# A change to a kernel

A Trainium2 kernel in raw Bass. Each change is traced through the code before it is run; then its result is given, and at the end why.

## The inputs

From the reference program:

~~~python
kernel_name = 'mk_seq_preln_d2_jaxref_r8_327f8a'
~~~

The reference program's inputs, by name, type and shape:

~~~text
L0_attn_h: float32 [4, 1024, 128]
L0_attn_W0: float32 [128, 384]
L0_attn_W1: float32 [128, 384]
L0_ffn_router_w: float32 [128, 8]
L0_ffn_router_b: float32 [8]
L0_ffn_W1: float32 [8, 128, 512]
L0_ffn_b1: float32 [8, 512]
L0_ffn_W2: float32 [8, 512, 128]
L0_ffn_b2: float32 [8, 128]
L1_attn_rms1_w: float32 [128]
L1_attn_rms2_w: float32 [128]
L1_attn_in_proj_w: float32 [512, 128]
L1_attn_conv_w: float32 [256, 4]
L1_attn_conv_b: float32 [256]
L1_attn_x_proj_w: float32 [40, 256]
L1_attn_dt_proj_w: float32 [256, 8]
L1_attn_dt_proj_b: float32 [256]
L1_attn_A_log: float32 [256, 16]
L1_attn_D_skip: float32 [256]
L1_attn_out_proj_w: float32 [128, 256]
L1_attn_fc1_w: float32 [256, 128]
L1_attn_fc1_b: float32 [256]
L1_attn_fc2_w: float32 [256, 256]
L1_attn_fc2_b: float32 [256]
L1_attn_fc3_w: float32 [128, 256]
L1_attn_fc3_b: float32 [128]
L1_ffn_wqkv: float32 [2, 128, 1536]
L1_ffn_q_scale: float32 [2, 64]
L1_ffn_k_scale: float32 [2, 64]
L1_ffn_wo: float32 [2, 512, 128]
L1_ffn_ln_g: float32 [2, 128]
L1_ffn_ln_b: float32 [2, 128]
L1_ffn_w1: float32 [2, 128, 682]
L1_ffn_b1: float32 [2, 682]
L1_ffn_w2: float32 [2, 341, 128]
L1_ffn_b2: float32 [2, 128]
~~~

## The kernel

This version passes the check below. Parts that the changes do not touch are left out, as marked.

~~~python
from contextlib import ExitStack
import numpy as np
import concourse.bass as bass
from concourse import mybir
F32 = mybir.dt.float32
BF16 = mybir.dt.bfloat16
U32 = mybir.dt.uint32
ACT = mybir.ActivationFunctionType
ALU = mybir.AluOpType
AX_X = mybir.AxisListType.X
P = 128
SEQS = 4
T = 1024
CH = 512
CHUNKS = T // CH
ALL = SEQS * T
EPS_LN = 1e-5
EPS_RMS = 1e-6
PRIME = 2
def done(t):
    return t + 1 + PRIME
def freed(t):
    return t - 1 + PRIME
def cols(t, width=CH):
    return bass.ds(t * width, width)
def semaphores(ctx, nc, stage, names):
    made = [nc.alloc_semaphore(f"{stage}_{n}") for n in names.split()]
    ctx.callback(nc.clear_and_free_semaphores, made)
    return made
# ... lines 30 to 41 left out
def min_gru(nc, mem, dram):
    x, centre, mean = mem["x"], mem["centre"], mem["mean"]
    with ExitStack() as ctx:
        def sb(name, shape, dt=F32):
            return ctx.enter_context(nc.sbuf_tensor(f"gru_{name}", shape, dt))
        w = sb("w", [P, 2, 3, P])
        square = sb("square", [P, 2, CH])
        log = sb("log", [P, 2, CH])
        rstd = sb("rstd", [P, 2, CH])
        h = [sb(f"h{n}", [P, 2, CH]) for n in range(3)]
        update = sb("update", [P, 2, CH])
# ... lines 53 to 58 left out
        bank = [ctx.enter_context(nc.psum_tensor(f"gru_bank{n}", [P, CH], F32)) for n in range(8)]
# ... lines 60 to 195 left out
E = 8
PARTS = 4
TOKEN_TILES = ALL // P
# ... lines 199 to 201 left out
def experts(nc, mem, dram):
    x, centre, mean, ident = mem["x"], mem["centre"], mem["mean"], mem["ident"]
    with ExitStack() as ctx:
        def sb(name, shape, dt=F32):
            return ctx.enter_context(nc.sbuf_tensor(f"moe_{name}", shape, dt))
# ... lines 207 to 209 left out
        before = sb("before", [P, P])
# ... lines 211 to 218 left out
        square = sb("square", [P, 2, CH])
        log = sb("log", [P, 2, CH])
# ... lines 221 to 226 left out
        total = sb("total", [P, E, TOKEN_TILES])
# ... lines 228 to 248 left out
        bank = [ctx.enter_context(nc.psum_tensor(f"moe_bank{n}", [P, CH], F32)) for n in range(8)]
# ... lines 250 to 257 left out
        def _(sp):
            first = [(router[:], dram["router_w"]), (router_b[:], dram["router_b"].partition_broadcast(P)),
# ... lines 260 to 291 left out
        def _(pe):
# ... lines 293 to 326 left out
            with pe.Fori(0, PAIRS) as b:
# ... lines 328 to 334 left out
                for m in range(2 * GROUP + 1):
# ... lines 336 to 347 left out
                    if m >= 1:
# ... lines 349 to 353 left out
                        to = bank[4 + g][:, j * P:(j + 1) * P]
# ... lines 355 to 460 left out
                    nc.vector.tensor_reduce(best[:, k], logits[:, k], AX_X, ALU.max).then_inc(s["first"], 1)
# ... lines 462 to 539 left out
def mamba(nc, mem, dram):
    x, centre, mean, ident = mem["x"], mem["centre"], mem["mean"], mem["ident"]
    branch = mem["branch"]
    STATES = 16
    STEPS = 2 * STATES
    with ExitStack() as ctx:
        def sb(name, shape, dt=F32):
            return ctx.enter_context(nc.sbuf_tensor(f"ssm_{name}", shape, dt))
# ... lines 548 to 573 left out
        square = b_all
        log = da
# ... lines 576 to 581 left out
        bank = [ctx.enter_context(nc.psum_tensor(f"ssm_bank{n}", [P, CH], F32)) for n in range(8)]
# ... lines 583 to 669 left out
        def _(act):
# ... lines 671 to 675 left out
            with act.Fori(0, SEQS) as b:
# ... lines 677 to 680 left out
                for k in range(2):
# ... lines 682 to 684 left out
                    nc.scalar.activation(log[:, k, 1], bank[2 + k][:], ACT.Ln, scale=1.0 + EPS_RMS,
                                         bias=EPS_RMS * EPS_LN).then_inc(s["log"], 1)
# ... lines 687 to 693 left out
            with act.Fori(0, SEQS) as b:
                for k in range(2):
# ... lines 696 to 703 left out
                    for half in range(2):
                        last = nc.scalar.activation(conv[:, k, half], bank[4 * k + half][:], ACT.Identity,
                                                    scale=conv_w[:, half, 3:4], bias=conv_b[:, half:half + 1])
# ... lines 707 to 718 left out
            with act.Fori(0, SEQS) as b:
# ... lines 720 to 725 left out
                for k in range(2):
# ... lines 727 to 729 left out
                    for half in range(2):
                        last = nc.scalar.activation(size[:, k, half], bank[2 + 2 * k + half][:], ACT.Abs,
                                                    bias=dt_b[:, half:half + 1])
# ... lines 733 to 777 left out
        def _(dve):
# ... lines 779 to 793 left out
            with dve.Fori(0, SEQS) as b:
                for k in range(2):
                    t = b * 2 + k
                    dve.wait_ge(s["tap"], done(t))
                    for tap, finished in ((2, "conv0"), (1, "conv1"), (0, "conv")):
                        for half in range(2):
                            at = raw[:, half, k * CH + tap:k * CH + tap + CH]
# ... lines 801 to 872 left out
def mlp(nc, mem, dram):
    x, mean, branch = mem["x"], mem["mean"], mem["branch"]
    with ExitStack() as ctx:
        def sb(name, shape, dt=F32):
            return ctx.enter_context(nc.sbuf_tensor(f"mlp_{name}", shape, dt))
# ... lines 878 to 881 left out
        bias = sb("bias", [P, 5])
        square = sb("square", [P, 2, CH])
        log = sb("log", [P, 2, CH])
# ... lines 885 to 887 left out
        bank = [ctx.enter_context(nc.psum_tensor(f"mlp_bank{n}", [P, CH], F32)) for n in range(8)]
        (weights, folded, sq, power, lg, rs, nm, up, act1, mid, act2, down, first, xd) = semaphores(
            ctx, nc, "mlp", "weights folded square power log rstd normed up hidden0 mid hidden1 down first x")
# ... lines 891 to 929 left out
        def _(act):
# ... lines 931 to 933 left out
            with act.Fori(0, SEQS) as b:
                for k in range(2):
                    t = b * 2 + k
                    nc.scalar.activation(square[:, k], branch[:, cols(t)], ACT.Square).then_inc(sq, 1)
                for k in range(2):
                    t = b * 2 + k
                    act.wait_ge(power, done(t))
                    nc.scalar.activation(log[:, k], bank[k][:], ACT.Ln, bias=EPS_RMS).then_inc(lg, 1)
                for k in range(2):
# ... lines 943 to 945 left out
                    nc.scalar.activation(rstd[:, k], log[:, k], ACT.Exp, scale=-0.5).then_inc(rs, 1)
                for k in range(2):
                    t = b * 2 + k
                    act.wait_ge(up, done(t))
                    for m in range(2):
                        last = nc.scalar.activation(hidden[0][:, k, m], bank[2 + 2 * k + m][:], ACT.Relu,
                                                    bias=bias[:, m:m + 1])
                    last.then_inc(act1, 1)
                for k in range(2):
# ... lines 955 to 957 left out
                    for m in range(2):
                        last = nc.scalar.activation(hidden[1][:, k, m], bank[2 + 2 * k + m][:], ACT.Relu,
                                                    bias=bias[:, 2 + m:3 + m])
                    last.then_inc(act2, 1)
        @block.vector
        def _(dve):
            for n in (nm, first, xd):
                dve.sem_inc(n, PRIME)
            dve.wait_ge(weights, 80)
            nc.vector.tensor_scalar(fc1[:], fc1[:], rms_w[:, 0:1], None, ALU.mult).then_inc(folded, 1)
            with dve.Fori(0, SEQS) as b:
                for k in range(2):
                    t = b * 2 + k
                    dve.wait_ge(rs, done(t))
                    dve.wait_ge(up, freed(t))
                    nc.vector.tensor_tensor(normed[:, k], branch[:, cols(t)], rstd[:, k], ALU.mult).then_inc(nm, 1)
                for k in range(2):
                    t = b * 2 + k
                    nc.vector.tensor_tensor(x[:, cols(t)], x[:, cols(t)], branch[:, cols(t)], ALU.add
                                            ).then_inc(first, 1)
                for k in range(2):
                    t = b * 2 + k
                    dve.wait_ge(down, done(t))
                    dve.wait_ge(first, done(t))
                    nc.vector.scalar_tensor_tensor(x[:, cols(t)], bank[k][:], bias[:, 4:5], x[:, cols(t)],
                                                   ALU.add, ALU.add).then_inc(xd, 1)
HEADS = 8
HEAD = 64
WINDOW = 64
# ... lines 987 to 993 stand in the diff
    x, centre, mean, branch = mem["x"], mem["centre"], mem["mean"], mem["branch"]
    with ExitStack() as ctx:
        def sb(name, shape, dt=F32):
            return ctx.enter_context(nc.sbuf_tensor(f"norm_{name}", shape, dt))
        square = sb("square", [P, 2, CH])
        log = sb("log", [P, 2, CH])
        rstd = sb("rstd", [P, 2, CH])
        bank = [ctx.enter_context(nc.psum_tensor(f"norm_bank{n}", [P, CH], F32)) for n in range(4)]
        centred, sq, variance, lg, rs, out = semaphores(ctx, nc, "norm", "centred square variance log rstd out")
        block = ctx.enter_context(nc.Block())
        @block.tensor
        def _(pe):
            for n in (centred, variance):
                pe.sem_inc(n, PRIME)
            with pe.Fori(0, SEQS) as b:
                for k in range(2):
                    t = b * 2 + k
                    pe.wait_ge(out, freed(t))
                    nc.tensor.matmul(bank[k][:], centre[:], x[:, cols(t)], start=True, stop=True).then_inc(centred, 1)
                for k in range(2):
                    t = b * 2 + k
                    pe.wait_ge(sq, done(t))
                    nc.tensor.matmul(bank[2 + k][:], mean[:], square[:, k], start=True, stop=True).then_inc(variance, 1)
        @block.scalar
        def _(act):
            for n in (sq, lg, rs):
                act.sem_inc(n, PRIME)
            act.preload_act_table_set("natural_log_exp_and_others")
            with act.Fori(0, SEQS) as b:
                for k in range(2):
                    t = b * 2 + k
                    act.wait_ge(centred, done(t))
                    nc.scalar.activation(square[:, k], bank[k][:], ACT.Square).then_inc(sq, 1)
                for k in range(2):
                    t = b * 2 + k
                    act.wait_ge(variance, done(t))
                    nc.scalar.activation(log[:, k], bank[2 + k][:], ACT.Ln, bias=EPS_LN).then_inc(lg, 1)
                for k in range(2):
                    t = b * 2 + k
                    act.wait_ge(lg, done(t))
                    act.wait_ge(out, freed(t))
                    nc.scalar.activation(rstd[:, k], log[:, k], ACT.Exp, scale=-0.5).then_inc(rs, 1)
        @block.vector
        def _(dve):
            dve.sem_inc(out, PRIME)
            with dve.Fori(0, SEQS) as b:
                for k in range(2):
# ... lines 1041 to 1049 stand in the diff
        def sb(name, shape, dt=F32):
            return ctx.enter_context(nc.sbuf_tensor(f"at{layer}_{name}", shape, dt))
        w = sb("w", [P, 3 * INNER])
        wo = sb("wo", [P, 4, P])
        eye16 = sb("eye16", [P, P], BF16)
        mask = sb("mask", [P, 2, TILE], BF16)
        turn = sb("turn", [P, 2, TILES, 2, HEAD])
        scales = sb("scales", [P, 2, 2, HEAD])
        hs = sb("hs", [P, 1 + T])
        qk = sb("qk", [P, 2, 2 * INNER])
        square = sb("square", [P, 2, 2 * INNER])
        direct = sb("direct", [P, 4, 2 * INNER])
        crossed = square
        sums = sb("sums", [P, 2, 2 * HEADS])
# ... lines 1064 to 1083 stand in the diff
            sp.dma_start(w[:], dram["wqkv"][layer]).then_inc(s["qkv_loaded"], 16)
            sp.dma_start(wo[:], dram["wo"][layer].rearrange("(c p) n -> p c n", p=P)).then_inc(s["qkv_loaded"], 16)
            sp.dma_start(eye16[:], dram["eye16"]).then_inc(s["qkv_loaded"], 16)
            sp.dma_start(mask[:], dram["mask"]).then_inc(s["qkv_loaded"], 16)
            sp.dma_start(turn[:], dram["turn"]).then_inc(s["tables_loaded"], 16)
            for n, name in enumerate(("q_scale", "k_scale")):
                row = dram[name][layer:layer + 1]
                for half in range(2):
                    h0, h1 = half * 32, (1 - half) * 32
                    if half == 0:
                        sp.dma_start(scales[:, 0, n], row.partition_broadcast(P)).then_inc(s["tables_loaded"], 16)
                    sp.dma_start(scales[:, 1, n, h0:h0 + 32], row[:, h1:h1 + 32].partition_broadcast(P)
                                 ).then_inc(s["tables_loaded"], 16)
# ... lines 1097 to 1284 stand in the diff
                nc.vector.tensor_tensor(turn[:, n], turn[:, n],
# ... lines 1286 to 1307 stand in the diff
                        for m in range(2):
                            of = qk[:, p, m * INNER:(m + 1) * INNER].rearrange("p (h d) -> p h d", d=HEAD)
# ... lines 1310 to 1352 stand in the diff
    with ExitStack() as ctx:
        def sb(name, shape, dt=F32):
            return ctx.enter_context(nc.sbuf_tensor(f"glu{layer}_{name}", shape, dt))
        w1 = sb("w1", [P, 2 * HID])
        w2 = sb("w2", [P, 3, P])
        ln_g = sb("ln_g", [P, 1])
        ln_b = sb("ln_b", [P, 1])
        b1 = sb("b1", [P, 2, 3])
        b2 = sb("b2", [P, 1])
        hs = sb("hs", [P, 1 + T])
        square = sb("square", [P, 2, CH])
        log = sb("log", [P, 2, CH])
        rstd = sb("rstd", [P, 2, CH])
        normed = sb("normed", [P, ALL])
        gelu = sb("gelu", [P, 2, 3, CH])
        prod = sb("prod", [P, 2, 3, CH])
        bank = [ctx.enter_context(nc.psum_tensor(f"glu{layer}_bank{n}", [P, CH], F32)) for n in range(8)]
        s = dict(zip(GLU.split(), semaphores(ctx, nc, f"glu{layer}", GLU)))
        (x_sem,) = semaphores(ctx, nc, f"glu{layer}", "x")
        block = ctx.enter_context(nc.Block())
        @block.sync
        def _(sp):
# ... lines 1375 to 1378 left out
            for c, (first, size) in enumerate(HID_PARTS):
                loads.append((w2[0:size, c], dram["w2"][layer, first:first + size]))
            for to, of in loads:
                sp.dma_start(to, of).then_inc(s["w_loaded"], 16)
# ... lines 1383 to 1385 left out
        def _(pe):
            for name in "centred variance up down".split():
                pe.sem_inc(s[name], PRIME)
            pe.wait_ge(s["w_loaded"], 16 * 8)
            for m in range(2):
                for c, (first, size) in enumerate(HID_PARTS):
                    last = nc.tensor.matmul(bank[6][0:size, 3 * m + c:3 * m + c + 1],
                                            w1[:, m * HID + first:m * HID + first + size], ln_b[:],
# ... lines 1394 to 1396 left out
            with pe.Fori(0, SEQS) as b:
                for k in range(2):
                    t = b * 2 + k
                    pe.wait_ge(s["hs"], done(t))
# ... lines 1401 to 1434 left out
        def _(act):
# ... lines 1436 to 1460 left out
            with act.Fori(0, SEQS) as b:
                for k in range(2):
# ... lines 1463 to 1465 left out
                    for c, (first, size) in enumerate(HID_PARTS):
                        last = nc.scalar.activation(gelu[0:size, k, c], bank[3 + c][0:size, :], ACT.Gelu,
                                                    bias=b1[0:size, 1, c:c + 1])
                    last.then_inc(s["act"], 1)
        @block.vector
        def _(dve):
# ... lines 1472 to 1489 left out
            def gated(t, k):
                dve.wait_ge(s["act"], done(t))
                dve.wait_ge(s["down"], freed(t))
                for c, (first, size) in enumerate(HID_PARTS):
                    last = nc.vector.scalar_tensor_tensor(prod[0:size, k, c], bank[c][0:size, :],
                                                          b1[0:size, 0, c:c + 1], gelu[0:size, k, c],
                                                          ALU.add, ALU.mult)
                last.then_inc(s["prod"], 1)
            def added(t, k):
                at = branch[:, cols(t)]
                dve.wait_ge(s["down"], done(t))
                nc.vector.scalar_tensor_tensor(at, bank[6 + k][:], b2[:, 0:1], at, ALU.add, ALU.add
                                               ).then_inc(s["branch"], 1)
                if layer == 1:
                    dve.wait_ge(s["branch"], done(t))
                    nc.vector.tensor_tensor(x[:, cols(t)], x[:, cols(t)], at, ALU.add).then_inc(x_sem, 1)
            gated(0, 0)
            with dve.Fori(0, SEQS - 1) as b:
                for k in range(2):
                    t = b * 2 + k
                    gated(t + 1, 1 - k)
                    added(t, k)
            gated(2 * SEQS - 1, 1)
            added(2 * SEQS - 2, 0)
            added(2 * SEQS - 1, 1)
def store_result(nc, mem, out):
    with ExitStack() as ctx:
        (stored,) = semaphores(ctx, nc, "end", "stored")
# ... lines 1518 to 1528 left out
def gated_mlp_second(nc, mem, dram):
    gated_mlp(nc, mem, dram, 1)
STAGES = [min_gru, experts, mamba, mlp, normalise, attend_first, gated_mlp_first, attend_second, gated_mlp_second]
def program(nc, dram, out, stages=None):
    with ExitStack() as ctx:
        mem = {name: ctx.enter_context(nc.sbuf_tensor(name, shape, F32)) for name, shape in (
            ("x", [P, ALL]), ("branch", [P, ALL]), ("centre", [P, P]), ("mean", [P, P]), ("ident", [P, P]))}
        load_constants(nc, mem, dram)
        nc.all_engine_barrier()
        for stage in STAGES if stages is None else stages:
            stage(nc, mem, dram)
            nc.all_engine_barrier()
        store_result(nc, mem, out)
def shape_constants():
    eye = np.eye(P, dtype=np.float32)
    mean = np.full((P, P), 1.0 / P, np.float32)
# ... lines 1545 to 1553 stand in the diff
    t = np.arange(T, dtype=np.float32)
    freqs = t[:, None] * inv_freq[None, :]
    base = (half + np.float32(0.4 * HEAD)) / np.float32(1.4 * HEAD)
    scale = base[None, :] ** ((t - T // 2) / np.float32(WINDOW // 2))[:, None]
    turn = np.zeros((2, T, 2, HEAD), np.float32)
    for n, size in ((0, 8.0 * scale), (1, 1.0 / scale)):
        turn[0, :, n] = np.tile(np.cos(freqs) * size, 2)
        turn[1, :, n] = np.concatenate([-np.sin(freqs) * size, np.sin(freqs) * size], 1)
    turn = turn.reshape(2, TILES, P, 2, HEAD).transpose(2, 0, 1, 3, 4)
    bf16 = mybir.dt.np(BF16)
    order = np.arange(E, 0, -1, dtype=np.float32)[None, :]
    index = np.arange(BLOCKS, dtype=np.float32)[None, :]
    going = np.ones((E, TOKEN_TILES), np.float32)
    going[:, 0] = 0.0
    return {"before": np.triu(np.ones((P, P), np.float32), 1), "index": index, "going": going.reshape(1, -1), "order": order, "eye16": eye.astype(bf16), "mask": mask.astype(bf16), "turn": turn, "ident": eye, "mean": mean, "centre": eye - mean, "pick": pick.astype(mybir.dt.np(BF16))}
def laid_out(i):
    def halves(v):
        return v.reshape(2, P, *v.shape[1:]).swapaxes(0, 1)
    x_proj = i["L1_attn_x_proj_w"].T
    dbc = np.zeros((2 * P, P), x_proj.dtype)
    dbc[:, 32:40] = x_proj[:, 0:8]
    for first in (0, 64, 96):
        dbc[:, first:first + 32] = x_proj[:, 8:40]
    fc2 = i["L1_attn_fc2_w"].T
    b1 = np.zeros((2, 2, 3 * P), i["L1_ffn_b1"].dtype)
    b1[:, :, 0:HID] = i["L1_ffn_b1"].reshape(2, 2, HID)
    return {
# ... lines 1581 to 1587 left out
        "wo": i["L1_ffn_wo"],
# ... lines 1589 to 1596 left out
        "in_w": i["L1_attn_in_proj_w"].T,
        "dbc_w": halves(dbc),
        "dt_w": i["L1_attn_dt_proj_w"].T,
        "out_w": halves(i["L1_attn_out_proj_w"].T),
# ... lines 1601 to 1616 left out
def kernel(**inputs):
# ... lines 1618 to 1623 left out
    dram = {k[3:]: nc.dram_tensor(k, v.shape, mybir.dt.from_np(v.dtype), kind="ExternalInput").ap()
# ... lines 1625 to 1629 left out
~~~

## The check

Each version is built for the chip and then run in the instruction-level simulator with its race detector on. The run must end, and the outputs must be finite and agree with the reference within bounds. A version can fail by a data race, a semaphore race, a deadlock, NaN or inf, wrong values, a read of memory that it has not written, or a refusal by the build. The simulator fills memory that was never written with NaN and refuses most reads of bytes that still belong to an earlier tile. The race detector takes semaphore waits and drains, with what follows from them, as order. Queue order serves between TensorE's matmuls and transposes, except in the row-tile case below; on another engine it does not order a compute instruction's write after an earlier compute instruction's read, whatever the distance. It also counts as data races, when nothing orders them, two engines on one PSUM bank and 32-partition quadrant, reads included; two matmuls from different row tiles of one tiling mode into one bank and quadrant; and two Pool instructions in which different Q7 cores both read or both write the same 16 partitions, the cores being counted from each operand's start partition. A wait on an engine's compute instruction covers its earlier compute instructions. Most reads of SBUF or PSUM bytes last written under another tensor's name are refused, padding included.

## Change 1, to the kernel above

~~~diff
--- before.py
+++ after.py
@@ -987,7 +987,6 @@
 INNER = HEADS * HEAD
 TILE = 128
 TILES = T // TILE
-LAG = 3
 HID = 341
 HID_PARTS = [(0, 128), (128, 128), (256, 85)]
 def normalise(nc, mem, dram):
@@ -1041,9 +1040,18 @@
                     t = b * 2 + k
                     dve.wait_ge(rs, done(t))
                     nc.vector.tensor_tensor(branch[:, cols(t)], bank[k][:], rstd[:, k], ALU.mult).then_inc(out, 1)
-ATTEND = ("qkv_loaded tables_loaded zeroed hs rotate0 rotate1 tables_ready proj qk_copied v_copied "
+ATTEND = ("qkv_loaded tables_loaded zeroed hs tables_ready proj qk_copied v_copied v_mixed "
           "square sums floor log rnorm direct crossed added scaled qkT qkT_copied "
-          "sim peak shifted prob total pT pT_copied av inv out oT oT_copied wo branch")
+          "sim peak shifted prob total inv weighted pT pT_copied av oT_copied wo branch")
+NORM, SCORE, EXP, VALUE, OUT = 1, 3, 4, 5, 6
+def steps(engine, step):
+    for i in range(TILES):
+        step(0, i, lambda lag: lag <= i)
+    with engine.Fori(1, SEQS) as b:
+        for i in range(TILES):
+            step(b, i, lambda lag: True)
+    for i in range(OUT):
+        step(SEQS, i, lambda lag: lag > i)
 def attend(nc, mem, dram, layer):
     branch, ident = mem["branch"], mem["ident"]
     with ExitStack() as ctx:
@@ -1064,20 +1072,19 @@
         floor = sb("floor", [P, 2, 2 * HEADS])
         log = sb("log", [P, 2, 2 * HEADS])
         rnorm = sb("rnorm", [P, 2, 2 * HEADS])
-        qT = sb("qT", [P, 4, T])
+        qT = sb("qT", [P, 2, 4, TILE])
         kT = sb("kT", [P, 4, WINDOW + T])
         v = sb("v", [P, TILES, INNER])
-        v_off = sb("v_off", [P, TILES, INNER])
+        v_mix = sb("v_mix", [P, TILES, INNER])
         peak = sb("peak", [P, 2, HEADS])
         prob = sb("prob", [P, 2, HEADS, TILE])
         pT = sb("pT", [P, HEADS, TILE])
         total = sb("total", [P, 2, HEADS])
         inv = sb("inv", [P, 2, HEADS])
-        out = sb("out", [P, 2, INNER])
         oT = sb("oT", [P, 2, 4, TILE])
         ps = ctx.enter_context(nc.psum_tensor(f"at{layer}_ps", [P, 8, CH], F32))
+        Q, K, V, TURN, SIM, AV = 0, 1, 2, 3, 5, 7
         s = dict(zip(ATTEND.split(), semaphores(ctx, nc, f"at{layer}", ATTEND)))
-        v_moved = semaphores(ctx, nc, f"at{layer}", "moved0 moved1")
         block = ctx.enter_context(nc.Block())
         @block.sync
         def _(sp):
@@ -1097,188 +1104,181 @@
             sp.wait_ge(s["tables_loaded"], 16 * 7)
         @block.tensor
         def _(pe):
-            for name in "proj qkT sim pT av oT wo".split():
+            for name in "proj qkT sim pT av wo".split():
                 pe.sem_inc(s[name], PRIME)
             pe.wait_ge(s["qkv_loaded"], 64)
-            with pe.Fori(0, SEQS) as b:
-                for i in range(TILES + LAG):
-                    if i < TILES:
-                        g = b * TILES + i
-                        p = i % 2
-                        if i == 0:
-                            pe.wait_ge(s["hs"], b + 1)
-                        pe.wait_ge(s["qk_copied"], freed(g))
-                        pe.wait_ge(s["v_copied"], freed(g))
-                        if i < 2:
-                            pe.wait_ge(s["branch"], b * TILES + PRIME)
-                        for m, to in enumerate((2 * p, 2 * p + 1, 4 + p)):
-                            last = nc.tensor.matmul(ps[:, to], hs[:, i * TILE:(i + 1) * TILE],
-                                                    w[:, m * INNER:(m + 1) * INNER], start=True, stop=True)
-                        last.then_inc(s["proj"], 1)
-                    if i >= LAG:
-                        g = b * TILES + i - LAG
-                        pe.wait_ge(s["scaled"], done(g))
-                        pe.wait_ge(s["qkT_copied"], freed(g + 1))
-                        for m in range(8):
-                            last = nc.tensor.transpose(ps[:, 6 + m // 4, (m % 4) * TILE:(m % 4 + 1) * TILE],
-                                                       direct[:, (i - LAG) % 4, m * TILE:(m + 1) * TILE], ident[:])
-                        last.then_inc(s["qkT"], 1)
-                def similarities(i):
-                    g = b * TILES + i
-                    p = i % 2
-                    pe.wait_ge(s["qkT_copied"], done(g))
-                    pe.wait_ge(s["shifted"], freed(g))
+            def step(b, i, live):
+                g = b * TILES + i
+                if live(SCORE):
+                    n, at_tile = g - SCORE, (i - SCORE) % TILES
+                    pe.wait_ge(s["scaled"], done(n))
+                    if live(OUT):
+                        pe.wait_ge(s["pT_copied"], done(g - OUT))
+                    for m in range(8):
+                        last = nc.tensor.transpose(ps[:, TURN + m // 4, (m % 4) * TILE:(m % 4 + 1) * TILE],
+                                                   direct[:, at_tile % 4, m * TILE:(m + 1) * TILE], ident[:])
+                    last.then_inc(s["qkT"], 1)
+                if live(0):
+                    if i % 4 == 0:
+                        pe.wait_ge(s["hs"], 2 * b + i // 4 + 1)
+                    pe.wait_ge(s["qk_copied"], freed(g + 1))
+                    pe.wait_ge(s["v_copied"], freed(g + 1))
+                    if live(OUT + 1):
+                        pe.wait_ge(s["branch"], done(g - OUT - 1))
+                    for m, to in enumerate((Q, K, V)):
+                        last = nc.tensor.matmul(ps[:, to], hs[:, i * TILE:(i + 1) * TILE],
+                                                w[:, m * INNER:(m + 1) * INNER], start=True, stop=True)
+                    last.then_inc(s["proj"], 1)
+                if live(SCORE):
+                    n, at_tile = g - SCORE, (i - SCORE) % TILES
+                    pe.wait_ge(s["qkT_copied"], done(n))
+                    pe.wait_ge(s["shifted"], freed(n + 1))
+                    first = int(at_tile == 0)
                     for parity in range(2):
-                        nc.tensor.matmul(ps[:, 2 * p + parity].rearrange("p (h j) -> p h j", h=4), eye16[:],
-                                         mask[:, int(i == 0):int(i == 0) + 1].broadcast_to([P, 4, TILE]),
+                        nc.tensor.matmul(ps[:, SIM + parity].rearrange("p (h j) -> p h j", h=4), eye16[:],
+                                         mask[:, first:first + 1].broadcast_to([P, 4, TILE]),
                                          start=True, stop=False, skip_group_check=True)
                     for h in range(HEADS):
                         at = slice(HEAD * (h % 2), HEAD * (h % 2) + HEAD)
-                        for q in range(2):
-                            last = nc.tensor.matmul(
-                                ps[64 * q:64 * q + 64, 2 * p + h % 2, (h // 2) * TILE:(h // 2 + 1) * TILE],
-                                qT[at, h // 2, i * TILE + 64 * q:i * TILE + 64 * q + 64],
-                                kT[at, h // 2, i * TILE + 64 * q:i * TILE + 64 * q + TILE],
-                                start=False, stop=True, skip_group_check=True)
+                        c = (h // 2) * TILE
+                        windows = at_tile * TILE
+                        for queries, keys, to in ((slice(0, 128), windows + WINDOW, c),
+                                                  (slice(0, 64), windows, c + WINDOW),
+                                                  (slice(64, 128), windows + 2 * WINDOW, c + WINDOW)):
+                            last = nc.tensor.matmul(ps[queries, SIM + h % 2, to:to + WINDOW],
+                                                    qT[at, at_tile % 2, h // 2, queries],
+                                                    kT[at, h // 2, keys:keys + WINDOW],
+                                                    start=False, stop=True, skip_group_check=True)
                     last.then_inc(s["sim"], 1)
-                pe.wait_ge(s["qk_copied"], done(b * TILES + TILES - 1))
-                pe.wait_ge(s["v_copied"], done(b * TILES + TILES - 1))
-                similarities(0)
-                similarities(1)
-                for i in range(TILES + 2):
-                    g = b * TILES + i
-                    p = i % 2
-                    if i < TILES:
-                        pe.wait_ge(s["prob"], done(g))
-                        pe.wait_ge(s["pT_copied"], freed(g + 1))
-                        for h in range(HEADS):
-                            last = nc.tensor.transpose(ps[:, 4 + h // 4, (h % 4) * TILE:(h % 4 + 1) * TILE],
-                                                       prob[:, p, h], ident[:])
-                        last.then_inc(s["pT"], 1)
-                    if i >= 2:
-                        pe.wait_ge(s["oT_copied"], done(g - 2))
-                        for m in range(4):
-                            last = nc.tensor.matmul(ps[:, 7, 0:TILE], wo[:, m], oT[:, p, m],
-                                                    start=m == 0, stop=m == 3)
-                        last.then_inc(s["wo"], 1)
-                    if i + 2 < TILES:
-                        similarities(i + 2)
-                    if i < TILES:
-                        if i == 0:
-                            pe.wait_ge(s["qkT_copied"], done(b * TILES + TILES - 1))
-                        pe.wait_ge(s["pT_copied"], done(g))
-                        pe.wait_ge(v_moved[i // 4], 32 * b + 32)
-                        pe.wait_ge(s["out"], freed(g + 1))
-                        for j in range(HEADS):
-                            h = 2 * (j % 4) + j // 4
-                            at = slice(h * HEAD, (h + 1) * HEAD)
-                            for q, values in ((0, v_off), (1, v)):
-                                last = nc.tensor.matmul(ps[64 * q:64 * q + 64, 6, at], pT[:, j, 64 * q:64 * q + 64],
-                                                        values[:, i, at], start=True, stop=True)
-                        last.then_inc(s["av"], 1)
-                    if 1 <= i <= TILES:
-                        pe.wait_ge(s["out"], done(g - 1))
-                        if i >= 2:
-                            pe.wait_ge(s["branch"], done(g - 2))
-                        for m in range(4):
-                            last = nc.tensor.transpose(ps[:, 7, m * TILE:(m + 1) * TILE],
-                                                       out[:, 1 - p, m * TILE:(m + 1) * TILE], ident[:])
-                        last.then_inc(s["oT"], 1)
+                if live(VALUE):
+                    n, half = g - VALUE, (i - VALUE) % 2
+                    pe.wait_ge(s["weighted"], done(n))
+                    for h in range(HEADS):
+                        last = nc.tensor.transpose(ps[:, TURN + h // 4, (h % 4) * TILE:(h % 4 + 1) * TILE],
+                                                   prob[:, half, h], ident[:])
+                    last.then_inc(s["pT"], 1)
+                if live(OUT):
+                    n, half = g - OUT, (i - OUT) % 2
+                    pe.wait_ge(s["oT_copied"], done(n))
+                    if live(0):
+                        pe.wait_ge(s["v_copied"], done(g))
+                    else:
+                        pe.wait_ge(s["branch"], freed(n + 1))
+                    for m in range(4):
+                        last = nc.tensor.matmul(ps[:, V, 0:TILE], wo[:, m], oT[:, half, m],
+                                                start=m == 0, stop=m == 3)
+                    last.then_inc(s["wo"], 1)
+                if live(VALUE):
+                    n, at_tile = g - VALUE, (i - VALUE) % TILES
+                    sequence = b if i >= VALUE else b - 1
+                    pe.wait_ge(s["pT_copied"], done(n))
+                    pe.wait_ge(s["v_copied"], done(n))
+                    pe.wait_ge(s["v_mixed"], sequence * (TILES - 1) + at_tile + PRIME)
+                    pe.wait_ge(s["oT_copied"], freed(n + 1))
+                    for j in range(HEADS):
+                        h = 2 * (j % 4) + j // 4
+                        to = slice(HEAD * (h % 2), HEAD * (h % 2) + HEAD)
+                        for q, values in ((0, v_mix), (1, v)):
+                            c = (h // 2) * TILE + q * WINDOW
+                            last = nc.tensor.matmul(ps[to, AV, c:c + WINDOW],
+                                                    values[:, at_tile, h * HEAD:(h + 1) * HEAD],
+                                                    pT[:, j, q * WINDOW:(q + 1) * WINDOW], start=True, stop=True)
+                    last.then_inc(s["av"], 1)
+            steps(pe, step)
         @block.scalar
         def _(act):
             for name in "qk_copied v_copied square log rnorm qkT_copied prob pT_copied oT_copied".split():
                 act.sem_inc(s[name], PRIME)
             act.preload_act_table_set("natural_log_exp_and_others")
             act.wait_ge(s["zeroed"], 3)
-            with act.Fori(0, SEQS) as b:
-                act.wait_ge(s["proj"], b * TILES + PRIME)
-                nc.scalar.activation(hs[0:64, 0:T], branch[0:64, bass.ds(b * T, T)], ACT.Copy)
-                nc.scalar.activation(hs[64:128, 1:1 + T], branch[64:128, bass.ds(b * T, T)], ACT.Copy
-                                     ).then_inc(s["hs"], 1)
-                for i in range(TILES + LAG):
-                    if i < TILES:
-                        g = b * TILES + i
-                        p = i % 2
-                        act.wait_ge(s["proj"], done(g))
-                        act.wait_ge(s["crossed"], freed(g))
-                        nc.scalar.activation(qk[:, p], ps[:, 2 * p:2 * p + 2].rearrange("p a n -> p (a n)"), ACT.Copy
-                                             ).then_inc(s["qk_copied"], 1)
-                        if i == 0:
-                            act.wait_ge(s["av"], b * TILES + PRIME)
-                        nc.scalar.activation(v[:, i], ps[:, 4 + p], ACT.Copy).then_inc(s["v_copied"], 1)
-                        act.wait_ge(s["qk_copied"], done(g))
-                        act.wait_ge(s["added"], freed(g))
-                        nc.scalar.activation(square[:, p], qk[:, p], ACT.Square).then_inc(s["square"], 1)
-                        if i % 4 == 3:
-                            part, first, last = i // 4, i - 3, i + 1
-                            act.wait_ge(s["v_copied"], done(g))
-                            lo = max(first, 1)
-                            act.dma_start(v_off[0:64, lo:last], v[64:128, lo - 1:last - 1]).then_inc(v_moved[part], 16)
-                            act.dma_start(v_off[64:128, first:last], v[0:64, first:last]).then_inc(v_moved[part], 16)
-                    if 1 <= i <= TILES:
-                        g = b * TILES + i - 1
-                        p = 1 - i % 2
-                        act.wait_ge(s["floor"], done(g))
-                        nc.scalar.activation(log[:, p], floor[:, p], ACT.Ln, scale=2.0 ** 30).then_inc(s["log"], 1)
-                        act.wait_ge(s["log"], done(g))
-                        act.wait_ge(s["scaled"], freed(g))
-                        nc.scalar.activation(rnorm[:, p], log[:, p], ACT.Exp, scale=-0.5,
-                                             bias=float(15 * np.log(2.0))).then_inc(s["rnorm"], 1)
-                    if i >= LAG:
-                        g = b * TILES + i - LAG
-                        act.wait_ge(s["qkT"], done(g))
-                        if i == LAG:
-                            act.wait_ge(s["sim"], b * TILES + PRIME)
-                        at = (i - LAG) * TILE
-                        nc.scalar.activation(qT[:, :, at:at + TILE],
-                                             ps[:, 6].rearrange("p (m t) -> p m t", m=4), ACT.Copy)
-                        nc.scalar.activation(kT[:, :, WINDOW + at:WINDOW + at + TILE],
-                                             ps[:, 7].rearrange("p (m t) -> p m t", m=4), ACT.Copy
-                                             ).then_inc(s["qkT_copied"], 1)
-                def exponentials(i):
-                    g = b * TILES + i
-                    act.wait_ge(s["shifted"], done(g))
-                    nc.scalar.activation(prob[:, i % 2], prob[:, i % 2], ACT.Exp).then_inc(s["prob"], 1)
-                exponentials(0)
-                for i in range(TILES + 1):
-                    g = b * TILES + i
-                    if i < TILES:
-                        act.wait_ge(s["pT"], done(g))
-                        act.wait_ge(s["av"], freed(g + 1))
-                        nc.scalar.activation(pT[:].rearrange("p h q -> p (h q)"),
-                                             ps[:, 4:6].rearrange("p a n -> p (a n)"), ACT.Copy
-                                             ).then_inc(s["pT_copied"], 1)
-                    if i + 1 < TILES:
-                        exponentials(i + 1)
-                    if i >= 1:
-                        act.wait_ge(s["oT"], done(g - 1))
-                        act.wait_ge(s["wo"], freed(g - 1))
-                        nc.scalar.activation(oT[:, (i - 1) % 2].rearrange("p m t -> p (m t)"), ps[:, 7], ACT.Copy
-                                             ).then_inc(s["oT_copied"], 1)
+            def step(b, i, live):
+                g = b * TILES + i
+                if live(0) and i < 2:
+                    if live(TILES):
+                        act.wait_ge(s["proj"], freed(g + 1 - i))
+                    nc.scalar.activation(hs[0:64, i * CH:(i + 1) * CH], branch[0:64, cols(b * 2 + i)], ACT.Copy)
+                    nc.scalar.activation(hs[64:128, 1 + i * CH:1 + (i + 1) * CH], branch[64:128, cols(b * 2 + i)],
+                                         ACT.Copy).then_inc(s["hs"], 1)
+                if live(SCORE):
+                    n, at_tile = g - SCORE, (i - SCORE) % TILES
+                    act.wait_ge(s["qkT"], done(n))
+                    act.wait_ge(s["sim"], freed(n))
+                    nc.scalar.activation(qT[:, at_tile % 2], ps[:, TURN].rearrange("p (m t) -> p m t", m=4), ACT.Copy)
+                    at = WINDOW + at_tile * TILE
+                    nc.scalar.activation(kT[:, :, at:at + TILE], ps[:, TURN + 1].rearrange("p (m t) -> p m t", m=4),
+                                         ACT.Copy).then_inc(s["qkT_copied"], 1)
+                if live(EXP):
+                    n, half = g - EXP, (i - EXP) % 2
+                    act.wait_ge(s["shifted"], done(n))
+                    nc.scalar.activation(prob[:, half], prob[:, half], ACT.Exp).then_inc(s["prob"], 1)
+                if live(NORM):
+                    n, half = g - NORM, (i - NORM) % 2
+                    act.wait_ge(s["floor"], done(n))
+                    nc.scalar.activation(log[:, half], floor[:, half], ACT.Ln, scale=2.0 ** 30).then_inc(s["log"], 1)
+                    act.wait_ge(s["log"], done(n))
+                    act.wait_ge(s["scaled"], freed(n))
+                    nc.scalar.activation(rnorm[:, half], log[:, half], ACT.Exp, scale=-0.5,
+                                         bias=float(15 * np.log(2.0))).then_inc(s["rnorm"], 1)
+                if live(0):
+                    act.wait_ge(s["proj"], done(g))
+                    act.wait_ge(s["crossed"], freed(g))
+                    nc.scalar.activation(qk[:, i % 2], ps[:, Q:Q + 2].rearrange("p a n -> p (a n)"), ACT.Copy
+                                         ).then_inc(s["qk_copied"], 1)
+                    nc.scalar.activation(v[:, i], ps[:, V], ACT.Copy)
+                    nc.scalar.activation(v_mix[0:64, i], ps[0:64, V], ACT.Copy).then_inc(s["v_copied"], 1)
+                if live(VALUE):
+                    n = g - VALUE
+                    act.wait_ge(s["pT"], done(n))
+                    act.wait_ge(s["av"], freed(n + 1))
+                    nc.scalar.activation(pT[:].rearrange("p h j -> p (h j)"),
+                                         ps[:, TURN:TURN + 2].rearrange("p a n -> p (a n)"), ACT.Copy
+                                         ).then_inc(s["pT_copied"], 1)
+                if live(0):
+                    act.wait_ge(s["qk_copied"], done(g))
+                    act.wait_ge(s["added"], freed(g))
+                    nc.scalar.activation(square[:, i % 2], qk[:, i % 2], ACT.Square).then_inc(s["square"], 1)
+                if live(VALUE):
+                    n, half = g - VALUE, (i - VALUE) % 2
+                    act.wait_ge(s["av"], done(n))
+                    act.wait_ge(s["wo"], freed(n))
+                    nc.scalar.activation(oT[:, half], ps[:, AV].rearrange("p (m t) -> p m t", m=4), ACT.Copy
+                                         ).then_inc(s["oT_copied"], 1)
+            steps(act, step)
         @block.gpsimd
         def _(pool):
-            for name in "added scaled".split():
+            for name in "added scaled weighted".split():
                 pool.sem_inc(s[name], PRIME)
-            with pool.Fori(0, SEQS) as b:
-                for i in range(TILES):
-                    g = b * TILES + i
-                    p, d = i % 2, i % 4
-                    pool.wait_ge(s["crossed"], done(g))
-                    nc.gpsimd.tensor_tensor(direct[:, d], direct[:, d], crossed[:, p], ALU.add
+            def step(b, i, live):
+                g = b * TILES + i
+                if live(NORM):
+                    n = g - NORM
+                    half, quarter = (i - NORM) % 2, (i - NORM) % 4
+                    pool.wait_ge(s["crossed"], done(n))
+                    nc.gpsimd.tensor_tensor(direct[:, quarter], direct[:, quarter], crossed[:, half], ALU.add
                                             ).then_inc(s["added"], 1)
-                    pool.wait_ge(s["added"], done(g))
-                    pool.wait_ge(s["rnorm"], done(g))
-                    nc.gpsimd.tensor_tensor(direct[:, d].rearrange("p (h e) -> p h e", e=HEAD),
-                                            direct[:, d].rearrange("p (h e) -> p h e", e=HEAD),
-                                            rnorm[:, p].unsqueeze(2).broadcast_to([P, 2 * HEADS, HEAD]),
+                if live(EXP):
+                    n, half = g - EXP, (i - EXP) % 2
+                    pool.wait_ge(s["inv"], done(n))
+                    nc.gpsimd.tensor_tensor(prob[:, half], prob[:, half],
+                                            inv[:, half].unsqueeze(2).broadcast_to([P, HEADS, TILE]), ALU.mult
+                                            ).then_inc(s["weighted"], 1)
+                if live(NORM):
+                    n = g - NORM
+                    half, quarter = (i - NORM) % 2, (i - NORM) % 4
+                    heads = direct[:, quarter].rearrange("p (h e) -> p h e", e=HEAD)
+                    pool.wait_ge(s["added"], done(n))
+                    pool.wait_ge(s["rnorm"], done(n))
+                    nc.gpsimd.tensor_tensor(heads, heads,
+                                            rnorm[:, half].unsqueeze(2).broadcast_to([P, 2 * HEADS, HEAD]),
                                             ALU.mult).then_inc(s["scaled"], 1)
+            steps(pool, step)
         @block.vector
         def _(dve):
-            for name in "sums floor direct crossed peak shifted total inv out branch".split():
+            for name in "v_mixed sums floor direct crossed peak shifted total inv branch".split():
                 dve.sem_inc(s[name], PRIME)
             nc.vector.memset(hs[64:128, 0:1], 0.0).then_inc(s["zeroed"], 1)
             nc.vector.memset(kT[:, :, 0:WINDOW], 0.0).then_inc(s["zeroed"], 1)
-            nc.vector.memset(v_off[0:64, 0], 0.0).then_inc(s["zeroed"], 1)
+            nc.vector.memset(v_mix[64:128, 0], 0.0).then_inc(s["zeroed"], 1)
             dve.wait_ge(s["tables_loaded"], 16 * 7)
             dve.wait_ge(s["zeroed"], 3)
             for n in range(2):
@@ -1286,22 +1286,23 @@
                                         scales[:, n].unsqueeze(1).broadcast_to([P, TILES, 2, HEAD]), ALU.mult
                                         ).then_inc(s["tables_ready"], 1)
             dve.wait_ge(s["tables_ready"], 2)
-            with dve.Fori(0, SEQS) as b:
-                for i in range(TILES):
-                    g = b * TILES + i
-                    p = i % 2
-                    dve.wait_ge(s["square"], done(g))
+            def step(b, i, live):
+                g = b * TILES + i
+                if live(NORM):
+                    n, at_tile = g - NORM, (i - NORM) % TILES
+                    p = at_tile % 2
+                    dve.wait_ge(s["square"], done(n))
                     nc.vector.tensor_reduce(sums[:, p], square[:, p].rearrange("p (h d) -> p h d", d=HEAD), AX_X,
                                             ALU.add).then_inc(s["sums"], 1)
-                    dve.wait_ge(s["sums"], done(g))
+                    dve.wait_ge(s["sums"], done(n))
                     nc.vector.tensor_scalar(floor[:, p], sums[:, p], 1e-24, None, ALU.max).then_inc(s["floor"], 1)
-                    if i >= 4:
-                        dve.wait_ge(s["qkT"], done(g - 4))
+                    if live(NORM + 4):
+                        dve.wait_ge(s["qkT"], done(n - 4))
                     for m in range(2):
                         of = qk[:, p, m * INNER:(m + 1) * INNER].rearrange("p (h d) -> p h d", d=HEAD)
-                        to = direct[:, i % 4, m * INNER:(m + 1) * INNER].rearrange("p (h d) -> p h d", d=HEAD)
-                        last = nc.vector.tensor_tensor(to, of, turn[:, 0, i, m:m + 1].broadcast_to([P, HEADS, HEAD]),
-                                                       ALU.mult)
+                        to = direct[:, at_tile % 4, m * INNER:(m + 1) * INNER].rearrange("p (h d) -> p h d", d=HEAD)
+                        last = nc.vector.tensor_tensor(
+                            to, of, turn[:, 0, at_tile, m:m + 1].broadcast_to([P, HEADS, HEAD]), ALU.mult)
                     last.then_inc(s["direct"], 1)
                     for half in range(2):
                         h0, h1 = 32 * half, 32 * (1 - half)
@@ -1310,43 +1311,34 @@
                             to = crossed[:, p, m * INNER:(m + 1) * INNER].rearrange("p (h d) -> p h d", d=HEAD)
                             last = nc.vector.tensor_tensor(
                                 to[:, :, h0:h0 + 32], of[:, :, h1:h1 + 32],
-                                turn[:, 1, i, m:m + 1, h0:h0 + 32].broadcast_to([P, HEADS, 32]), ALU.mult)
+                                turn[:, 1, at_tile, m:m + 1, h0:h0 + 32].broadcast_to([P, HEADS, 32]), ALU.mult)
                     last.then_inc(s["crossed"], 1)
-                def shifted_scores(i):
-                    g = b * TILES + i
-                    p = i % 2
-                    dve.wait_ge(s["sim"], done(g))
-                    scores = ps[:, 2 * p:2 * p + 2].rearrange("p a (h j) -> p (a h) j", h=4)
-                    nc.vector.tensor_reduce(peak[:, p], scores, AX_X, ALU.max).then_inc(s["peak"], 1)
-                    dve.wait_ge(s["peak"], done(g))
-                    dve.wait_ge(s["pT"], freed(g))
-                    dve.wait_ge(s["total"], freed(g))
-                    nc.vector.tensor_tensor(prob[:, p], scores,
-                                            peak[:, p].unsqueeze(2).broadcast_to([P, HEADS, TILE]),
+                if live(EXP):
+                    n, half = g - EXP, (i - EXP) % 2
+                    dve.wait_ge(s["prob"], done(n))
+                    nc.vector.tensor_reduce(total[:, half], prob[:, half], AX_X, ALU.add).then_inc(s["total"], 1)
+                    dve.wait_ge(s["total"], done(n))
+                    dve.wait_ge(s["weighted"], freed(n))
+                    nc.vector.reciprocal(inv[:, half], total[:, half]).then_inc(s["inv"], 1)
+                if live(SCORE):
+                    n, half = g - SCORE, (i - SCORE) % 2
+                    dve.wait_ge(s["sim"], done(n))
+                    scores = ps[:, SIM:SIM + 2].rearrange("p a (h j) -> p (a h) j", h=4)
+                    nc.vector.tensor_reduce(peak[:, half], scores, AX_X, ALU.max).then_inc(s["peak"], 1)
+                    dve.wait_ge(s["peak"], done(n))
+                    dve.wait_ge(s["pT"], freed(n))
+                    nc.vector.tensor_tensor(prob[:, half], scores,
+                                            peak[:, half].unsqueeze(2).broadcast_to([P, HEADS, TILE]),
                                             ALU.subtract).then_inc(s["shifted"], 1)
-                shifted_scores(0)
-                for i in range(TILES + 2):
-                    g = b * TILES + i
-                    p = i % 2
-                    if i + 1 < TILES:
-                        shifted_scores(i + 1)
-                    if i >= 2:
-                        at = branch[:, cols(g - 2, TILE)]
-                        dve.wait_ge(s["wo"], done(g - 2))
-                        nc.vector.tensor_tensor(at, at, ps[:, 7, 0:TILE], ALU.add).then_inc(s["branch"], 1)
-                    if i < TILES:
-                        dve.wait_ge(s["prob"], done(g))
-                        nc.vector.tensor_reduce(total[:, p], prob[:, p], AX_X, ALU.add).then_inc(s["total"], 1)
-                        dve.wait_ge(s["total"], done(g))
-                        nc.vector.reciprocal(inv[:, p], total[:, p]).then_inc(s["inv"], 1)
-                        dve.wait_ge(s["inv"], done(g))
-                        dve.wait_ge(s["av"], done(g))
-                        dve.wait_ge(s["oT"], freed(g))
-                        nc.vector.tensor_tensor(
-                            out[:, p].rearrange("p (h a d) -> p a h d", a=2, d=HEAD),
-                            ps[:, 6].rearrange("p (h a d) -> p a h d", a=2, d=HEAD),
-                            inv[:, p].rearrange("p (a h) -> p a h", a=2).unsqueeze(3).broadcast_to([P, 2, 4, HEAD]),
-                            ALU.mult).then_inc(s["out"], 1)
+                if live(0) and i > 0:
+                    dve.wait_ge(s["v_copied"], done(g - 1))
+                    nc.vector.tensor_copy(v_mix[64:128, i], v[64:128, i - 1]).then_inc(s["v_mixed"], 1)
+                if live(OUT):
+                    n = g - OUT
+                    at = branch[:, cols(n, TILE)]
+                    dve.wait_ge(s["wo"], done(n))
+                    nc.vector.tensor_tensor(at, at, ps[:, V, 0:TILE], ALU.add).then_inc(s["branch"], 1)
+            steps(dve, step)
 GLU = ("w_loaded lb_done biased folded zeroed hs centred square variance log rstd normed up gate act prod down branch")
 def gated_mlp(nc, mem, dram, layer):
     branch, x, centre, mean = mem["branch"], mem["x"], mem["centre"], mem["mean"]
@@ -1545,9 +1537,10 @@
     pick = np.zeros((P, 32, P), np.float32)
     for first in (0, 64, 96):
         pick[first + np.arange(32), np.arange(32)] = 1.0
-    query, key = np.arange(TILE)[:, None] % WINDOW, np.arange(TILE)[None, :]
-    masked = (key - WINDOW > query) | (query > key)
-    first = masked | ((np.arange(TILE)[:, None] < WINDOW) & (key < WINDOW))
+    query, key = np.arange(TILE)[:, None] % WINDOW, np.arange(TILE)[None, :] % WINDOW
+    own = (np.arange(TILE)[:, None] < WINDOW) == (np.arange(TILE)[None, :] < WINDOW)
+    masked = np.where(own, key > query, query > key)
+    first = masked | ((np.arange(TILE)[:, None] < WINDOW) & (np.arange(TILE)[None, :] >= WINDOW))
     mask = np.where(np.stack([masked, first], 1), np.float32(-1e30), np.float32(0))
     half = np.arange(0, HEAD, 2, dtype=np.float32)
     inv_freq = (np.float32(1.0) / np.float32(10000.0) ** (half / np.float32(HEAD))).astype(np.float32)
~~~

### Trace

1. Hunks in order.
 - `LAG` goes.
 - `ATTEND` loses rotate0/1, out, oT and gains `v_mixed`, `weighted`. `steps` drives one skewed pipeline with lags NORM 1, SCORE 3, EXP 4, VALUE 5, OUT 6.
 - `qT` becomes [P,2,4,TILE], `v_mix` replaces `v_off`, `out` goes. Banks: Q0, K1, V2, TURN3-4, SIM5-6, AV7.
 - PE, ACT, Pool and DVE programs are rewritten.
 - The mask is recomputed for the mixed key layout.

2. Counts. PRIME 2 gives done(t)=t+3, freed(t)=t+1. `hs`, `zeroed`, `qkv_loaded`, `tables_loaded`, `tables_ready` are unprimed. PE primes proj, qkT, sim, pT, av, wo; ACT primes its nine; Pool primes added, scaled, weighted; DVE primes v_mixed and the rest. All waited names are covered. `hs` wait is `2*b + i//4 + 1`: tile 0 needs 1, tile 4 needs 2, and ACT increments at i=0 and i=1. This matches.

3. `steps`: prologue i=0..7 with `lag <= i`; the loop has every lag live; the epilogue i=0..5 has `lag > i`. Epilogue SCORE runs for i=0,1,2 (n=29,30,31), EXP for 0..3, VALUE for 0..4, OUT for 0..5. In the epilogue live(0) is false. live(OUT+1)=live(7) is false in prologue i<7; live(TILES)=live(8) is false throughout the prologue. Each covers n from 0 to 31 once. Is `s` with b an int in the epilogue safe? `cols(n, TILE)` takes an int; fine.

4. PE order in a trip: qkT(g-3), proj(g), sim(g-3), pT(g-5), wo(g-6), av(g-5). ACT: hs, qT/kT(g-3), exp(g-4), norm(g-1), qk/v(g), pT(g-5), square(g), oT(g-5). DVE: norm products(g-1), total(g-4), peak/shift(g-3), v_mix(g), branch(g-6). Pool: added(g-1), weighted(g-4), scaled(g-1).

5. Deadlock. PE qkT(g-3) needs scaled(g-3), from Pool trip g-2, and pT_copied(g-6), from ACT trip g-1. ACT trip g-1 there needs pT(g-6), PE trip g-1. PE proj(g) needs qk_copied, v_copied freed(g+1)=g+2, meaning g-1 copied, ACT trip g-1. branch done(g-7) is DVE trip g-1. ACT qk copy(g-1) needs floor(g-2), DVE trip g-1 start, needing square(g-2), ACT trip g-2. Sim(g-3) needs qkT_copied this trip, and shifted(g-4) from DVE trip g-1, which follows total(g-5). PE pT(g-5) needs weighted(g-5), Pool trip g-1: inv(g-5), DVE trip g-1, prob(g-5), ACT trip g-1. wo(g-6) needs oT_copied(g-6), ACT trip g-1, and v_copied(g), ACT trip g. ACT reaches v copy after exp(g-4) (shifted(g-4), DVE trip g-1) and norm(g-1) (floor(g-1), DVE trip g start, square(g-1)). rnorm waits scaled freed(g-1): g-3, fine. qk copy waits crossed freed(g): g-2, and DVE trip g-1 does crossed(g-2). The DVE direct(g-1) waits qkT(g-5). ACT pT copy needs PE pT(g-5); PE pT stands before wo and av, so no cycle. oT copy needs av(g-5), which needs pT_copied(g-5) and v_mixed. Square(g) waits added freed(g)=g-2, Pool trip g-1. DVE shift(g-3) needs sim(g-3). No cycle found.

6. hs rewrite. At trip (b,0), ACT waits proj freed(g+1)=g+2, i.e. g projections, so all of the previous sequence. At i=1 freed(g)=g+1 with g=8b+1 gives 8b+2: also 8b projections. The shifted write touches column 1+512..1024; hs columns 1..512 from half 0. Tile 3 reads 384..511, written by half 0. Tile 4 reads column 512: half 0 on the upper partitions and half 1 on the lower; wait is 2. Does the second half write a byte tile 3 reads? It starts at 512 lower and 513 upper, so no. Branch input is rewritten only by branch(n) after wo(n) of that tile, long after proj. hs reads branch columns of sequence b, whereas the DVE updates earlier sequences.

7. Q, K, V banks. proj(g) writes V after branch(g-7). wo(g-6) writes V after v_copied(g), then proj(g+1) waits branch done(g-6). `v_copied` increments only on the second ACT read; a wait covers earlier ACT work. First trips without live(7): no wo yet (g≤6; wo begins in trip 6, after proj 6; proj 7 waits branch(0)). In the epilogue wo(n) waits branch freed(n+1)=n+2, i.e. branch up to n-1. At n=26 (i=0) no V copy is pending since v_copied(31) was waited in trip 31. Closed.

8. TURN banks. qkT(g-3) waits pT_copied(g-6); pT(g-6) was last there. In the prologue i=3..5 there is no wait but also no pT earlier. Is the previous qkT(g-4) copied? Sim in trip g-1 waited it. pT(g-5) follows sim's wait on qkT_copied(g-3). In trips 3,4 no pT. In the epilogue i=3,4: pT(30), pT(31) with SCORE dead. pT(30) in trip 35 writes TURN after pT(29); av(29) waited pT_copied(29). Closed.

9. SIM and AV. Sim(n) waits shifted freed(n+1)=n+2, i.e. n-1 shifted; peak is an earlier DVE read. AV: av(n) waits oT_copied freed(n+1), so n-1 copied. Sim score matmuls: for odd heads the operands start at partition 64, K=64; even at 0. Row tiles 0 and 64 write to separate banks `SIM + h % 2`, so row tiles do not share a bank; the mask matmul is K=128 in the full mode, and the removed code had the same split. AV writes: contraction is 128 rows and output partitions 0-63 or 64-127, so only column tiles differ. start=True clears only its quadrants' bits; nothing accumulates.

10. Sim values. Own block: queries 0..127 at key column windows+64, width 64, holds tile keys 0..63 in columns 0..63. For queries 0-63, columns 64..127 take keys at kT `windows`, the previous tile's last 64; for queries 64-127, kT windows+128, tile keys 64..127. So upper queries have columns 0-63 = previous window and 64-127 = own. Mask `own` = equal halves: key>query masked when own, query>key otherwise: the old rule's key-64>query and query>key. The first mask blocks query<64, key≥64. It agrees. v_mix pairs with q=1? The code pairs pT columns by transposed queries: q=0 (lower queries) uses v_mix with pT[:, j, 0:64], where partitions are keys: 0-63 own tile v[0:64], 64-127 previous v[64:128]. `v_mix[0:64,i]` from V, `v_mix[64:128,i]` from `v[64:128, i-1]`. Upper uses v directly: 0-63 and 64-127. Correct. Tile 0's upper half is zeroed.

11. kT overwrite. kT(n) of the next sequence is written by ACT at trip n+3 after sim freed(n)=n+1, i.e. n-2 similarities done. Sequence tile 0 (n=8) writes kT columns 64..191 with sims through 6 waited; sim(7) reads columns 896..1087. Tile 0 touches neither; for tile 1, n=9 waits sim(7). qT slots alternate: n waits n-2. The WINDOW prefix stays zero. Closed.

12. v and v_mix reuse across sequences. ACT writes v[:, i] at trip g: the last reader is av(g-8), done in PE trip g-3; ACT oT(g-6) waited av(g-6) in trip g-1. DVE `v_mix[64:128,i]` at trip g overwrites av(g-8)'s read with only wait v_copied done(g-1). ACT v copy(g-1) follows oT(g-7) on ACT, which waited av done(g-7), so av(g-8) is ordered through ACT. ACT v[i-1] rewrite versus the DVE v_mix read eight trips earlier: av waited v_mixed, ACT waited av. For tile 7: v[7] has no v_mix reader. `v_mixed` wait: sequence*7+at_tile+2; at_tile 3 in sequence 0 needs 5 = 2+3 increments. Right.

13. prob slots. shift(n) waits pT freed(n)=n+1, n-2 transposed. total(n) reads after prob(n). Pool weighted(n) waits inv(n), which follows total's read. inv(n) waits weighted n-2. total(n) overwrites total(n-2): reciprocal(n-2) is DVE's own read. A write after an earlier read on the same engine needs order: DVE then waited on weighted(n-3) or later, whose Pool waited inv(n-3), and total(n) waits prob(n), through shifted(n), which waited pT(n-2), weighted(n-2), inv(n-2). Ordered. peak(n) over peak(n-2): sim(n) waited shifted(n-1), covering earlier. sums/floor: square(n) waited added(n-2), crossed(n-2), after floor(n-2); floor over ACT's log read: square(n) on ACT follows log. Its increment covers earlier work.

14. qk and direct. qk copy(g) waits crossed(g-2), but square(g-2)'s read on ACT: crossed(g-2) follows DVE waiting square(g-2). `crossed = square`: DVE writes over sums' read of the same slot, waiting `sums done(n)`. square(g) waits added(g-2). direct slot n waits qkT(n-4). log(n) writes over rnorm(n-2)'s read. Is rnorm(n-2) read of log ordered before log(n)? PE qkT(n-2) waits scaled(n-2), and ACT waited qkT(g-3)=qkT(n-2) earlier in the same trip; scaled(n-2) waited rnorm(n-2). For n=2 in trip 3, qkT(0) is waited; n=1 uses another slot. Ordered.

15. pT and oT. pT copy(n) waits av freed(n+1): n-1 done. oT(n) waits wo n-2. Operands are legal: Pool touches only SBUF; two-input DVE ops use one PSUM input; DVE v_mix copy is 64→64. Pool's in-place `prob` has every core on its own partitions.

16. Forecast. The riskiest new access is DVE's `v_mix[64:128, i]` write against av(g-8), closed through `act.wait_ge(s["av"], done(n))` before `v_copied`. No fault survived, so a pass is expected, with unseen tail lines the remaining doubt.

Verdict before the run: it passes the check (chance of passing: 77 in 100).

### Result

The version passed the check.

## Why change 1 passed

A near version failed with a data race:

~~~text
PsumBankConflict: PSUM bank conflict (core 0): PE WRITE(at0_ps) and the earlier DVE READ(at0_ps) both use PSUM bank 2, partitions 0-31, and nothing orders them: the earlier instruction is DVE instruction #1443 and engine PE is only synchronized with DVE instructions through #1441.
Prior Instruction I-6233 : DVE TensorTensor out=[dt.float32@branch_set:R[DVE_tmp_6238][[4096, 128], [1, 128]]] in=[dt.float32@branch_set:R[DVE_tmp_6238][[4096, 128], [1, 128]], dt.float32@at0_ps_set+1024:[[4096, 128], [1, 128]]] op=AluOpType.add  update:S[at0_branch]++1
[cut]
~~~

From that version to this one:

~~~diff
--- before.py
+++ after.py
@@ -1163,4 +1163,6 @@
                     if live(0):
                         pe.wait_ge(s["v_copied"], done(g))
+                    else:
+                        pe.wait_ge(s["branch"], freed(n + 1))
                     for m in range(4):
                         last = nc.tensor.matmul(ps[:, V, 0:TILE], wo[:, m], oT[:, half, m],
~~~

The easiest place to break is bank `V`, shared by `proj`, the V copy, `wo` and the DVE add into `branch`. While `live(0)` holds, `proj(g)` waits `branch` done(g-7), so `wo(g-6)` cannot meet the add that read the previous `wo`. The epilogue has no `proj`, so that order is gone. There the line `pe.wait_ge(s["branch"], freed(n + 1))` replaces it: n+2 with PRIME 2 means n increments, tiles 0 to n-1, so the last add has read the bank before `wo(n)` writes it.

The near version lacks only that line and its `else:`, and its message names PE writing bank 2 while a DVE add reads it at `at0_ps`, with PE synchronized through #1441 only. The pair is likely `wo(26)` against the add of tile 25. PE's latest DVE wait there is `shifted` of tile 28, followed in DVE's order by the `v_mix` copy and then that add, which fits 1441 and 1443.

The deciding rule is in the check (two engines on one bank and quadrant, reads included) and in the Trainium skill's PSUM page, which reports such pairs as a `PSUM_COLLISION` on trn2. The near version was not run on a chip.

The trace in hindsight. The forecast was right. Step 7 decided it: it followed bank `V` into the epilogue and read freed(n+1) as n+2, "branch up to n-1", which is the order the near version lacks. Recounted, n=26 at i=0 needs 28, that is 2 primed plus 26 adds, tiles 0 to 25. One number in step 12 is false: the `v_mix` read of `v[:, i - 1]` comes seven trips before ACT rewrites that slot, not eight, and the order through `av` holds all the same. The conclusions of the other steps hold. Step 16 ranked the `v_mix` write as riskiest; step 12 closes it, through `av` waited on ACT before the later `v_copied`. The pass settles the deadlock question of step 5 and the "unseen tail lines" doubt of step 16 for the simulator only.

To carry over. When a loop is skewed into a software pipeline, check in the drain trips which waits belonged to stages that no longer run. For each shared PSUM bank, name the wait that still orders the next matmul after the last engine's read.
